# A change to a kernel

A Trainium2 kernel in Tile. Each change is traced through the code before it is run; then its result is given, and at the end why.

## The inputs

From the reference program:

~~~python
kernel_name = 'mk_gps_d1_gnn_r16_56a22f'
~~~

The reference program's inputs, by name, type and shape:

~~~text
x: float32 [3125, 256]
src: int32 [103125]
dst: int32 [103125]
edge_attr_5: float32 [103125, 5]
node_type_19: int32 [3125]
L0_gnn_Wk: float32 [19, 256, 192]
L0_gnn_bk: float32 [19, 192]
L0_gnn_Wq: float32 [19, 256, 192]
L0_gnn_bq: float32 [19, 192]
L0_gnn_Wv: float32 [19, 256, 192]
L0_gnn_bv: float32 [19, 192]
L0_gnn_Wa: float32 [19, 512, 256]
L0_gnn_ba: float32 [19, 256]
L0_gnn_gamma: float32 [19, 256]
L0_gnn_beta: float32 [19, 256]
L0_gnn_w_time: float32 [32]
L0_gnn_b_time: float32 [32]
L0_mix_wq: float32 [256, 256]
L0_mix_bq: float32 [256]
L0_mix_wk: float32 [256, 256]
L0_mix_bk: float32 [256]
L0_mix_wv: float32 [256, 256]
L0_mix_bv: float32 [256]
L0_mix_wo: float32 [256, 256]
L0_mix_bo: float32 [256]
L0_ffn_gate_w: float32 [256, 16]
L0_ffn_gate_b: float32 [16]
L0_ffn_w1: float32 [16, 256, 512]
L0_ffn_b1: float32 [16, 512]
L0_ffn_w2: float32 [16, 512, 256]
L0_ffn_b2: float32 [16, 256]
L0_ffn_gamma: float32 [256]
L0_ffn_beta: float32 [256]
~~~

## The kernel

This version passes the check below. Parts that the changes do not touch are left out, as marked.

~~~python
import math
from contextlib import ExitStack, nullcontext
import concourse.bass as bass
import concourse.tile as tile
from concourse import mybir
from concourse.bass import IndirectOffsetOnAxis
from concourse.masks import make_identity
from concourse._compat import with_exitstack
F32 = mybir.dt.float32
I32 = mybir.dt.int32
AF = mybir.ActivationFunctionType
OP = mybir.AluOpType
AX = mybir.AxisListType
PSUM = bass.MemoryType.PSUM
DRAM = bass.MemoryType.DRAM
P = 128
D = 256
TD = 32
GH = 4
DK = (D - TD) // GH
PROJ = D - 2 * TD
# ... lines 22 to 31 left out
KC = 4 * CAP
VC = KC + PROJ
QC = VC + PROJ
ROW = QC + DK
WC = ROW - KC
TAILH = PROJ - 3 * DK
# ... lines 38 to 40 left out
KEEP = PROJ + 2 * TD
# ... lines 42 to 46 left out
def bc(ap, axis, n):
    u = ap.unsqueeze(axis)
    shape = list(u.shape)
    shape[axis] = n
    return u.to_broadcast(shape)
def slots_of_blocks(N, E, NB):
    mean = E / N - 1.0
# ... lines 54 to 56 left out
    slots = []
    for i in range(NB):
        f = min(1.0 - (NB - 1 - i) * P / N, 1.0)
        f += 3.0 * math.sqrt(f * (1.0 - f) / N)
        k, c = 0, p[0]
        while k < CAP - 1 and c < f:
            k += 1
            c += p[k]
        slots.append(min(k + 1, CAP))
    slots[-1] = CAP
    return slots
@with_exitstack
def gnn_mix_moe_kernel(ctx: ExitStack, tc: tile.TileContext, a, out):
    nc = tc.nc
    N = a["x"].shape[0]
    E = a["src"].shape[0]
    T = a["L0_gnn_Wk"].shape[0]
# ... lines 74 to 80 stand in the diff
    rows = [P] * FULL + ([TAIL] if TAIL else [])
    NTR = len(rows)
    FC = F // P
    INV_SQRT_DK = 1.0 / math.sqrt(DK)
    slots = slots_of_blocks(N, E, NT)
    JS = (N - T) // P + T
    dram = ctx.enter_context(tc.tile_pool(name="dram", bufs=1, space=DRAM))
    table = dram.tile([NP + (2 + JS) * P, ROW], F32, name="table")
    xkeep = dram.tile([NP, D], F32, name="xkeep")
    JT = (2 * N - NE) // P + NE
    DZ = D + 2
    zbuf = dram.tile([(JT + 2) * P, DZ], F32, name="zbuf")
# ... lines 93 to 98 stand in the diff
    gbuf = dram.tile([T, 2 * DZ], F32, name="gbuf")
    recs = dram.tile([P * EW + LIST, 4], F32, name="recs")
    ends = dram.tile([P * LR, ET], F32, name="ends")
    order = dram.tile([NP, 4], F32, name="order")
    kept = [dram.tile([P, EDGE * c], F32, name=f"kept{i}") for i, c in enumerate(slots)]
    merged = [dram.tile([NP + P, SROW], F32, name=f"merged{d}") for d in range(2)]
    const = ctx.enter_context(tc.tile_pool(name="const", bufs=1))
    ident = const.tile([P, P], F32, name="ident")
    make_identity(nc, ident)
    ones = const.tile([P, P], F32, name="ones")
    nc.vector.memset(ones, 1.0)
    one_c = ones[:, 0:1]
    eps_c = const.tile([P, 1], F32, name="eps_c")
    nc.vector.memset(eps_c, EPS)
    before = const.tile([P, P], F32, name="before")
    nc.gpsimd.affine_select(before, ones, pattern=[[-1, P]], compare_op=OP.is_gt, fill=0.0, base=0,
# ... lines 115 to 126 left out
    live = const.tile([P, 1], F32, name="live")
    nc.vector.tensor_scalar(live, pcol, float(TAIL), None, op0=OP.is_lt)
# ... lines 129 to 133 left out
    owner_s = const.tile([1, JS], I32, name="owner_s")
    sel_s = const.tile([T, JS], F32, name="sel_s")
    bad = const.tile([P, 5], F32, name="bad")
    nc.vector.memset(bad, 0.0)
    zero = const.tile([P, WC], F32, name="zero")
    nc.vector.memset(zero, 0.0)
    ordt = const.tile([P, NT, 4], F32, name="ordt")
    stats = ctx.enter_context(tc.tile_pool(name="stats", bufs=1))
    type_p = stats.tile([P, NT], I32, name="type_p")
    if NP > N:
# ... lines 144 to 147 left out
    if TAIL:
        nc.gpsimd.dma_start(type_p[:TAIL, FULL:], nt_in[FULL * P:].unsqueeze(1))
    first = ctx.enter_context(ExitStack())
    right = first.enter_context(ExitStack())
    ep = right.enter_context(tc.tile_pool(name="eprep", bufs=1, side="right"))
    e2 = right.enter_context(tc.tile_pool(name="eprep2", bufs=2, side="right"))
    ps_c = right.enter_context(tc.tile_pool(name="ps_c", bufs=1, space=PSUM, side="right"))
    def load_rows(eng, dst, src, size, width, c0, c1):
        full = max(size - c1, -1) // width + 1
        for p0, p1 in ((0, full // 16 * 16), (full // 16 * 16, full)):
            if p1 > p0:
                eng.dma_start(dst[p0:p1, :], bass.AP(tensor=src.tensor, offset=src.offset + p0 * width + c0,
                                                     ap=[[width, p1 - p0], [1, c1 - c0]]))
        n = size - full * width - c0
        if n > 0:
            eng.dma_start(dst[full:full + 1, :n], bass.AP(tensor=src.tensor, offset=src.offset + full * width + c0,
                                                          ap=[[width, 1], [1, n]]))
    idx = ep.tile([P, EW + 1], I32, name="idx")
    nc.vector.memset(idx, N)
    load_rows(nc.sync, idx, a["dst"], E, EW, 0, EW + 1)
    turned = first.enter_context(tc.tile_pool(name="turned", bufs=1))
    normed = ExitStack()
    XN = normed.enter_context(tc.tile_pool(name="normed", bufs=1, side="right")).tile([P, NT, DX], F32, name="XN")
    XNT = turned.tile([P, 2, NP], F32, name="XNT")
    GROUP = 6
    groups = [(t, min(GROUP, FULL - t)) for t in range(0, FULL, GROUP)] + ([(FULL, 1)] if NP > N else [])
    if NP > N:
        nc.vector.memset(XN[:, FULL, :], 0.0)
    home_i = stats.tile([P, NT], I32, name="home_i")
    nc.gpsimd.iota(home_i, pattern=[[P, NT]], base=0, channel_multiplier=1)
    nc.vector.tensor_copy(XN[:, :, D], home_i)
    for i, (t, n) in enumerate(groups):
        eng = nc.sync if i % 2 == 0 else nc.scalar
        if t < FULL:
            eng.dma_start(XN[:, t:t + n, :D], a["x"][t * P:(t + n) * P, :].rearrange("(t p) d -> p t d", p=P))
        elif TAIL:
            eng.dma_start(XN[:TAIL, FULL, :D], a["x"][FULL * P:, :])
    mw = first.enter_context(tc.tile_pool(name="mixw", bufs=1))
    wqkv = mw.tile([P, 2, 3, D], F32, name="wqkv")
    for i, k in enumerate(("wq", "wk", "wv")):
# ... lines 188 to 197 stand in the diff
    nc.vector.tensor_scalar(bq1, bqc, 1.0, None, op0=OP.add)
    heads = mw.tile([P, P // MD], F32, name="heads")
    nc.gpsimd.affine_select(heads, ones[:, :P // MD], pattern=[[-MD, P // MD]], compare_op=OP.is_ge,
                            fill=0.0, base=0, channel_multiplier=1)
    nc.gpsimd.affine_select(heads, heads, pattern=[[MD, P // MD]], compare_op=OP.is_ge,
                            fill=0.0, base=MD - 1, channel_multiplier=-1)
    state = mw.tile([P, 2, P + P // MD], F32, name="state")
    zp = first.enter_context(tc.tile_pool(name="zero", bufs=1))
    none = ep.tile([P, ROW], F32, name="none")
    nc.gpsimd.memset(none, -1.0)
# ... lines 208 to 213 stand in the diff
    nc.gpsimd.dma_start(recs[P * EW:, :], zero[:LIST, :4])
    wp = first.enter_context(tc.tile_pool(name="wproj", bufs=1))
    w = wp.tile([P, T, 2, WC], F32, name="w")
    def transposed(dst, src, pool, name):
        p = pool.tile([P, 2, P], F32, name=name)
        for c in range(2):
            nc.tensor.transpose(p[:, c, :], src[:, c * P:(c + 1) * P], ident)
        nc.scalar.copy(dst, p)
    def running(gp, src, n, shape, name):
        dst, step = gp.tile(shape, F32, name=name), 1
        while step <= n:
            nc.vector.tensor_copy(dst[:, :step], src[:, :step])
            nc.vector.tensor_tensor(dst[:, step:], src[:, step:], src[:, :n + 1 - step], OP.add)
            src, dst, step = dst, src, 2 * step
        return src
    def sorted_rows(gp, ps_r, pick, K, J):
        S3 = [P, NT, K]
# ... lines 231 to 234 left out
        nc.tensor.matmul(total.rearrange("p t e -> p (t e)"), ones, pv, start=True, stop=True)
        run = gp.tile([P, NT + 1, K], F32, name="run0")
        nc.vector.memset(run[:, 0, :], 0.0)
        nc.vector.tensor_copy(run[:, 1:, :], total)
        run = running(gp, run, NT, [P, NT + 1, K], "run1")
        sa = gp.tile([P, K + 1], F32, name="tiles0")
# ... lines 241 to 245 left out
        sa = running(gp, sa, K, [P, K + 1], "tiles1")
# ... lines 247 to 250 left out
        done = gp.tile([P, J, K], F32, name="done")
        nc.vector.tensor_tensor(done, bc(sa[:, 1:], 1, J), bc(iota, 2, K), OP.is_le)
        own = gp.tile([P, J], F32, name="own")
        nc.vector.tensor_reduce(own, done, AX.X, OP.add)
        nc.vector.tensor_scalar(own, own, float(K - 1), None, op0=OP.min)
        base = gp.tile(S3, F32, name="base")
        nc.vector.tensor_tensor(base, run[:, :NT, :], rank, OP.add)
        start = gp.tile([P, K], F32, name="start")
        nc.vector.tensor_scalar(start, sa[:, :K], float(P), None, op0=OP.mult)
        nc.vector.tensor_tensor(base, base, bc(start, 1, NT), OP.add)
        return base, own
    def row_of(gp, hots, base, K, far, dst):
        at = gp.tile([P, NT, K], F32, name="at")
        nc.vector.tensor_tensor(at, hots, base, OP.mult)
        ra = gp.tile([P, NT], F32, name="ra")
        nc.vector.tensor_reduce(ra, at, AX.X, OP.add)
        if NP > N:
# ... lines 268 to 272 left out
    def scatter_rows(buf, idx, src, group):
        i = nc.gpsimd.indirect_dma_start(out=buf[:, :], out_offset=IndirectOffsetOnAxis(ap=idx, axis=0),
                                         in_=src, in_offset=None)
# ... lines 276 to 281 left out
    def owner_of(eng, stage, owner, j, most):
        with tc.issue_after(last[eng, stage, j - 2]) if j > 1 else nullcontext():
            return getattr(nc, eng).value_load(owner[0:1, j:j + 1], min_val=0, max_val=most - 1)
# ... lines 285 to 291 left out
    nc.vector.tensor_reduce(bad[:, 0:1], down, AX.X, OP.max)
    ps = ps_c.tile([P, LR, P], F32, name="ps_first")
    for r in range(LR):
        nc.tensor.transpose(ps[:, r, :], nf[:, r * ET:r * ET + 1].to_broadcast([P, P]), ident)
    firsts = ep.tile([P, LR * P], F32, name="firsts")
    nc.scalar.copy(firsts, ps.rearrange("p r q -> p (r q)"))
    node_i = ep.tile([P, NT], I32, name="node_i")
    nc.gpsimd.iota(node_i, pattern=[[P, NT]], base=0, channel_multiplier=1)
    rec = ep.tile([P, NT, 4], F32, name="rec")
    node = rec[:, :, 0]
# ... lines 302 to 308 stand in the diff
    row_i = ep.tile([P, NT], I32, name="row_i")
# ... lines 310 to 319 stand in the diff
        nc.vector.tensor_copy(type_f, type_p)
        nc.vector.tensor_scalar(gtype, type_f, 0.0, None, op0=OP.max)
        pick = gp.tile([P, NT, T], F32, name="pick")
        nc.vector.tensor_tensor(pick, bc(type_f, 2, T), bc(seq[:, :T], 1, NT), OP.is_equal)
        base, own = sorted_rows(gp, ps_r, pick, T, JS)
        row_of(gp, pick, base, T, JS * P, stype_f)
        nc.vector.tensor_copy(stype, stype_f)
        nc.vector.tensor_copy(owner_s, own[0:1, :])
        nc.vector.tensor_scalar(sel_s, own[:T, :], pcol[:T], None, op0=OP.is_equal)
    mv = stats.tile([P, NT, 2], F32, name="mv_x")
    rs = stats.tile([P, NT], F32, name="r_x")
    with tc.tile_pool(name="ps_t", bufs=2, space=PSUM) as ps_t:
        for g0, gn in groups:
# ... lines 333 to 337 left out
            nc.scalar.activation(rs[:, gs], mv[:, gs, 1], AF.Sqrt, bias=eps_c)
            nc.vector.reciprocal(rs[:, gs], rs[:, gs])
            for t in range(g0, g0 + gn):
                nc.vector.tensor_scalar(XN[:, t, :D], XN[:, t, :D], mv[:, t, 0:1], rs[:, t:t + 1],
                                        op0=OP.subtract, op1=OP.mult)
                transposed(XNT[:, :, t * P:(t + 1) * P], XN[:, t, :D], ps_t, "pt")
# ... lines 344 to 347 left out
    nc.vector.scalar_tensor_tensor(start[:, :NT], row, float(ET), within, op0=OP.mult, op1=OP.add)
# ... lines 349 to 353 left out
    ps = ps_c.tile([P, NT], F32, name="ps_next")
    nc.tensor.matmul(ps, shift[:, 0, :], start[:, :NT], start=True, stop=False)
    nc.tensor.matmul(ps, shift[:, 1, :], start[:, 1:], start=False, stop=True)
    deg = ep.tile([P, NT], F32, name="deg")
    nc.vector.tensor_tensor(deg, ps, start[:, :NT], OP.subtract)
    if NP > N:
        nc.vector.tensor_scalar(deg[:, FULL:], deg[:, FULL:], live, None, op0=OP.mult)
    over = ep.tile([P, 2, NT], F32, name="over")
    nc.vector.tensor_scalar(over[:, 0, :], deg, float(CAP), None, op0=OP.is_gt)
    nc.vector.tensor_scalar(over[:, 1, :], deg, 0.0, None, op0=OP.is_lt)
    nc.vector.tensor_reduce(bad[:, 1:2], over.rearrange("p k t -> p (k t)"), AX.X, OP.max)
# ... lines 365 to 370 stand in the diff
        kind = gp.tile([P, NT], F32, name="kind")
        nc.vector.tensor_copy(kind, rec[:, :, 2])
        pick = gp.tile([P, NT, K], F32, name="pick")
        nc.vector.tensor_tensor(pick, bc(kind, 2, K), bc(seq[:, :K], 1, NT), OP.is_equal)
        run = gp.tile([P, NT + 1, K], F32, name="run0")
        nc.vector.memset(run[:, 0, :], 0.0)
        nc.vector.tensor_copy(run[:, 1:, :], pick)
        run = running(gp, run, NT, [P, NT + 1, K], "run")
        ps = ps_d.tile([P, K], F32, name="ps_tot")
        nc.tensor.matmul(ps, ones, run[:, NT, :], start=True, stop=True)
        tot = gp.tile([P, K + 1], F32, name="tot0")
        nc.vector.memset(tot[:, 0:1], 0.0)
        nc.vector.tensor_copy(tot[:, 1:], ps)
        tot = running(gp, tot, K, [P, K + 1], "tot")
        place = gp.tile([P, NT], F32, name="place")
        step = 512 // K
        for t0 in range(0, NT, step):
            n = min(step, NT - t0)
            pr = ps_d.tile([P, step, K], F32, name="pr", bufs=1)
# ... lines 390 to 396 stand in the diff
        place_i = ep.tile([P, NT], I32, name="place_i")
        nc.vector.tensor_copy(place_i, place)
    normed.close()
    wb = ep.tile([P, 2, TD], F32, name="wb")
    for i, k in enumerate(("w_time", "b_time")):
        s = a[f"L0_gnn_{k}"]
        nc.scalar.dma_start(wb[:, i, :], bass.AP(tensor=s.tensor, offset=s.offset, ap=[[0, P], [1, TD]]))
    most = ep.tile([P, 4], F32, name="most")
    QT = EW // 4
    for q in range(4):
# ... lines 407 to 414 stand in the diff
        rc = e2.tile([P, QT, 4], F32, name="rc")
        nc.vector.tensor_copy(rc[:, :, 0], ri)
        for k, c in ((1, 1), (2, 0), (3, 2)):
            nc.scalar.activation(rc[:, :, k], raw[:, :, c], AF.Ln, bias=one_c)
        nc.vector.tensor_reduce(most[:, q:q + 1], rc[:, :, 1:], AX.XY, OP.max, apply_absolute_value=True)
        nc.scalar.dma_start(recs[:P * EW, :].rearrange("(p t) c -> p t c", t=EW)[:, q * QT:(q + 1) * QT, :], rc)
    def load_w(dst, src, eng):
        for c in range(2):
            eng.dma_start(dst[:, :, c, :], src[:, c * P:(c + 1) * P, :].rearrange("t p o -> p t o"))
    def fold(dst, src):
        nc.vector.tensor_tensor(dst, src[..., :DK], src[..., DK:2 * DK], OP.add)
# ... lines 426 to 455 stand in the diff
    nc.vector.tensor_scalar(top[:, 0:1], top[:, 0:1], top[:, 1:2], top[:, 2:3], op0=OP.mult, op1=OP.add)
    nc.vector.tensor_scalar(bad[:, 4:5], top[:, 0:1], 2.0 * HALF_TURN, None, op0=OP.is_gt)
# ... lines 458 to 463 stand in the diff
    ps_kv = mix_ps.enter_context(tc.tile_pool(name="ps_kv", bufs=2, space=PSUM))
    acc = [ps_s.tile([P, 512], F32, name=f"acc{c}") for c in range(2)]
    VB = 3
    vs = [ms.tile([P, 2, P + 1], F32, name=f"v{i}", bufs=1) for i in range(VB)]
    for v in vs:
# ... lines 469 to 484 stand in the diff
    for c in range(2):
        nc.vector.tensor_tensor(
            state[:, c, :P].rearrange("p (h e) -> p h e", e=MD),
            acc[c][:, :P].rearrange("p (h e) -> p h e", e=MD), bc(heads, 2, MD), OP.mult)
        nc.vector.tensor_scalar(state[:, c, P:], heads, acc[c][:, P:P + 1], None, op0=OP.mult)
    mix_ps.close()
    right.close()
    wb2 = first.enter_context(tc.tile_pool(name="bias", bufs=1))
    mx = first.enter_context(tc.tile_pool(name="mix", bufs=2))
    ord_i = const.tile([P, 3, NT], I32, name="ord_i")
    counts = const.tile([P, NT, 2], F32, name="counts")
    minus = const.tile([P, NT], F32, name="minus")
    def ordered():
        for k, c in enumerate((0, 1, 3)):
            nc.vector.tensor_copy(ord_i[:, k, :], ordt[:, :, c])
        full = wb2.tile([P, NT], F32, name="full")
        nc.vector.tensor_scalar(minus, ordt[:, :, 0], -1.0, None, op0=OP.mult)
        nc.vector.tensor_scalar(counts[:, :, 1], ordt[:, :, 2], 2.0, None, op0=OP.mult)
        for i, c in enumerate(slots):
            nc.vector.tensor_scalar(counts[:, i, 0:1], counts[:, i, 1:], -2.0 * c, None, op0=OP.add)
        nc.vector.tensor_scalar(full, counts[:, :, 0], 0.0, None, op0=OP.is_gt)
        nc.vector.tensor_reduce(bad[:, 2:3], full, AX.X, OP.max)
    consts = const.tile([P, 2], F32, name="consts")
# ... lines 508 to 514 stand in the diff
        G = work[i, "G"] = bp.tile([P, 4 * CAP], F32, name="G", bufs=4)
        gather_rows(G[:, :4 * c], recs, ord_i[:, 1, i:i + 1])
    def compare_list(i):
        c, h = slots[i], slots[i] // 2
        deg = ordt[:, i, 2:3]
        g = work[i, "G"][:, :4 * c].rearrange("p (s c) -> p s c", c=4)
        KT = work[i, "KT"] = bp.tile([P, EDGE * CAP], F32, name="KT", bufs=3)
        k = KT[:, :3 * c].rearrange("p (m s) -> p s m", m=3)
        V = work[i, "V"] = bp.tile([P, CAP], F32, name="V")
        nc.vector.tensor_scalar(V[:, :c], seq[:, :c], deg, None, op0=OP.is_lt)
        nc.vector.scalar_tensor_tensor(k[:, :, 0], g[:, :, 0], spare, V[:, :c], op0=OP.subtract, op1=OP.mult)
        nc.scalar.activation(k[:, :, 0], k[:, :, 0], AF.Identity, bias=spare)
        nc.scalar.activation(k[:, :, 2], V[:, :c], AF.Identity, bias=consts[:, 1:], scale=-NEG)
# ... lines 528 to 541 left out
    def finish_list(i):
        c, h = slots[i], slots[i] // 2
        G, KT, V, (q1, q2) = (work.pop((i, n)) for n in ("G", "KT", "V", "q"))
# ... lines 545 to 554 left out
        nc.scalar.activation(k[:, :, 1], twin[:, :c], AF.Identity, bias=minus[:, i:i + 1], scale=-TWIN)
# ... lines 556 to 558 left out
        nc.scalar.activation(R[:, :c], key[:, :c], AF.Identity, bias=consts[:, 0:1])
        for m in range(3):
            nc.scalar.copy(R[:, (m + 1) * CAP:(m + 1) * CAP + c], own[:, :, 2 - m, 0])
        nc.sync.dma_start(kept[i], KT[:, :EDGE * c])
        work[i, "R"] = R
    def write_list(i):
        at = bp.tile([P, 1], I32, name="at")
        nc.gpsimd.tensor_copy(at, ord_i[:, 0, i:i + 1])
        scatter_rows(table, at, work.pop((i, "R")), "table")
    n_lists = [0]
    def lists():
        u = n_lists[0]
        n_lists[0] += 1
        blocks = list(reversed(range(NT)))
        if u + 2 < NT:
            fetch_list(blocks[u + 2])
        if 0 < u <= NT:
            finish_list(blocks[u - 1])
        if u < NT:
# ... lines 578 to 587 stand in the diff
        ps_q = ps_pool.enter_context(tc.tile_pool(name="ps_q", bufs=1, space=PSUM))
        def turn_tile(j):
            xTs[j] = mp.tile([P, 2, P], F32, name="xT", bufs=4)
            transposed(xTs[j], xrs[j][:, :D], ps_p, "ps_xt")
        def project(j):
# ... lines 593 to 608 stand in the diff
            nc.gpsimd.tensor_copy(to, tnode[:, j:j + 1])
            i = nc.gpsimd.indirect_dma_start(out=table[:, :], out_offset=IndirectOffsetOnAxis(ap=to, axis=0), in_=prow,
                                             in_offset=None, element_offset=KC)
            tc.declare_no_dep(i.ins, group="table", reason="each row and part has its own place")
            tc.add_to_no_dep_group("table", i.ins)
# ... lines 614 to 620 stand in the diff
                h = halves[u - 1]
                nc.vector.tensor_tensor(h[:, 0], h[:, 0], h[:, 1], OP.add)
            if 1 < u <= T + 1:
                nc.sync.dma_start(wsum[:, u - 2, :], halves.pop(u - 2)[:, 0])
        qTs, oTs, os, xts = {}, {}, {}, {}
        def queries(t0):
            nt = min(4, NT - t0)
            cols = slice(t0 * P, (t0 + nt) * P)
            qT = mx.tile([P, 2, 4 * P], F32, name="qT", bufs=2)
            for c in range(2):
                ps = ps_q.tile([P, 512], F32, name="ps_q")
                for i in range(2):
                    nc.tensor.matmul(ps[:, :nt * P], wqkv[:, i, 0, c * P:(c + 1) * P], XNT[:, i, cols],
                                     start=(i == 0), stop=(i == 1))
                low = mx.tile([P, 4 * P], F32, name="lowq", bufs=1)
                nc.vector.tensor_scalar(low[:, :nt * P], ps[:, :nt * P], bqc[:, c:c + 1], 0.0, op0=OP.add, op1=OP.min)
                nc.scalar.activation(low[:, :nt * P], low[:, :nt * P], AF.Exp)
                nc.vector.scalar_tensor_tensor(qT[:, c, :nt * P], ps[:, :nt * P], bq1[:, c:c + 1], low[:, :nt * P],
# ... lines 639 to 641 left out
        def mixes(t):
# ... lines 643 to 649 left out
            qT = qTs.pop(t)
# ... lines 651 to 658 left out
        def turns(t):
            oTs[t] = mx.tile([P, 2, P], F32, name="oT")
            transposed(oTs[t], os.pop(t), ps_p, "ps_xt")
        def puts(t):
            ps = ps_q.tile([P, D], F32, name="ps_y")
            oT = oTs.pop(t)
# ... lines 665 to 668 left out
        def mix(t):
            if t > 2:
                nc.sync.dma_start(xkeep[(t - 3) * P:(t - 2) * P, :], xts.pop(t - 3))
# ... lines 672 to 685 left out
        for j in range(JS):
# ... lines 687 to 690 left out
            prow = project(j)
# ... lines 692 to 701 left out
            place(j, prow)
        for u in range(JS // 2, T + 2):
# ... lines 704 to 708 left out
        ps_pool.close()
    first.close()
    nodes = table[:NP + P, :]
    def fill_rows():
        nc.sync.dma_start(abuf.rearrange("(t p) d -> p t d", p=P), bc(zero[:, :D], 1, JS + 1))
        nc.sync.dma_start(zbuf.rearrange("(t p) d -> p t d", p=P), bc(zero[:, :DZ], 1, JT + 2))
    edge_blocks(tc, a, nodes, kept, abuf, slots, ordt, ord_i, counts, bad, ident, ones, scatter_rows, gather_rows,
                fill_rows, INV_SQRT_DK)
    late = ctx.enter_context(tc.tile_pool(name="late", bufs=1))
    X = late.tile([P, NT, D], F32, name="X")
    Z = late.tile([P, NT, 2, DZ], F32, name="Z")
# ... lines 720 to 723 left out
    wout = ctx.enter_context(ExitStack())
    wp = wout.enter_context(tc.tile_pool(name="wout", bufs=1, side="right"))
    wa = wp.tile([P, T, 2 * D], F32, name="wa")
    step = 4
    for k in range(0, T, step):
        n = min(step, T - k)
        nc.sync.dma_start(wa[:, k:k + n, :], wsum[:, k:k + n, :])
    ba = wp.tile([T, D], F32, name="ba")
    nc.scalar.dma_start(ba, a["L0_gnn_ba"])
    with tc.tile_pool(name="flag", bufs=1) as fp, tc.tile_pool(name="ps_f", bufs=1, space=PSUM) as ps_f:
        any_bad = fp.tile([P, 1], F32, name="any_bad")
        nc.vector.tensor_reduce(any_bad, bad, AX.X, OP.max)
        ps = ps_f.tile([P, 1], F32, name="ps_bad")
        nc.tensor.matmul(ps, ones, any_bad, start=True, stop=True)
        general = fp.tile([1, 1], I32, name="general")
        nc.vector.tensor_scalar(general, ps[0:1, :], 0.5, None, op0=OP.is_gt)
        take = nc.values_load(general[0:1, 0:1], min_val=0, max_val=1)
# ... lines 741 to 743 left out
    op = wout.enter_context(tc.tile_pool(name="out", bufs=4, side="right"))
    def deviation(mv, rs, gs):
        nc.scalar.activation(rs[:, gs], mv[:, gs, 1], AF.Sqrt, bias=eps_c)
    def scales_of(mv, rs, ms, gs):
        nc.vector.reciprocal(rs[:, gs], rs[:, gs])
        nc.vector.scalar_tensor_tensor(ms[:, gs], mv[:, gs, 0], -1.0, rs[:, gs], op0=OP.mult, op1=OP.mult)
    def spans(n, step):
        return [(k, min(k + step, n)) for k in range(0, n, step)]
# ... lines 752 to 754 left out
    def moments(mv, t, src, name):
        st = stats.tile([P, nc.vector.BN_STATS_DIM], F32, name=f"s_{name}", bufs=4)
        nc.vector.bn_stats(st, src)
        nc.vector.bn_aggr(mv[:, t, :], st)
    QUAD = 4
    with tc.tile_pool(name="ps_out", bufs=QUAD, space=PSUM) as ps_out, tc.manual_schedule():
        mv, rs, ms = statistics(JS, "y")
        ars, yrs, agTs = {}, {}, {}
        def load(j):
            ars[j] = op.tile([P, D], F32, name="ar", bufs=2 * QUAD)
            nc.sync.dma_start(ars[j], abuf[j * P:(j + 1) * P, :])
            yrs[j] = op.tile([P, DX], F32, name="yr", bufs=4 * QUAD)
            nc.sync.dma_start(yrs[j], xbuf[j * P:(j + 1) * P, :])
        def turn(j):
            agTs[j] = op.tile([P, 2, P], F32, name="agT", bufs=2 * QUAD)
            transposed(agTs[j], ars.pop(j), ps_out, "ps_at")
        def scale_rows(t):
            gather_rows(Z[:, t].rearrange("p k d -> p (k d)"), gbuf, gtype[:, t:t + 1])
        def shift_rows(t):
            nc.vector.tensor_tensor(X[:, t, :], X[:, t, :], Z[:, t, 1, :D], OP.add)
        def write(j0, j1):
            for j in range(j0, j1):
                yo = op.tile([P, D], F32, name="yo")
                nc.scalar.activation(yo, yrs.pop(j)[:, :D], AF.Identity, bias=ms[:, j:j + 1], scale=rs[:, j:j + 1])
# ... lines 779 to 787 left out
        for i, (j0, j1) in enumerate(groups):
# ... lines 789 to 798 left out
            for j in range(j0, j1):
                kp = nc.tensor.value_load(owner_s[0:1, j:j + 1], min_val=0, max_val=T - 1)
                ps = ps_out.tile([P, D], F32, name="ps_yo")
                nc.tensor.matmul(ps, sel_s[:, j:j + 1].to_broadcast([T, P]), ba, start=True, stop=False)
                agT = agTs.pop(j)
                for c in range(2):
                    nc.tensor.matmul(ps, agT[:, c, :],
                                     wa[:, bass.ds(kp, 1), c * D:(c + 1) * D].rearrange("p t o -> p (t o)"),
# ... lines 807 to 815 left out
            scales_of(mv, rs, ms, slice(j0, j1))
# ... lines 817 to 823 left out
    wout.close()
    with tc.tile_pool(name="moec", bufs=1) as mc, tc.tile_pool(name="moew", bufs=1) as mw:
        w2 = mw.tile([P, NE, FC, D], F32, name="w2")
# ... lines 827 to 832 left out
        with tc.tile_pool(name="gate", bufs=1) as gp, tc.tile_pool(name="gate2", bufs=2) as g2, tc.tile_pool(
            name="ps_g", bufs=2, space=PSUM
        ) as ps_g, tc.tile_pool(name="ps_r", bufs=1, space=PSUM) as ps_r:
# ... lines 836 to 838 left out
            src = a["L0_ffn_gate_b"]
            nc.sync.dma_start(gbias, bass.AP(tensor=src.tensor, offset=src.offset, ap=[[0, P], [1, NE]]))
# ... lines 841 to 844 left out
            mv, rs, ms = statistics(NT, "z")
# ... lines 846 to 848 left out
            with tc.manual_schedule():
# ... lines 850 to 860 left out
                def gates(t0, t1):
                    def norm(t, k):
                        nc.scalar.activation(Z[:, t, k, :D], X[:, t, :], AF.Identity, bias=ms[:, t:t + 1],
# ... lines 864 to 877 left out
                for i, (t0, t1) in enumerate(parts):
# ... lines 879 to 882 left out
                    for t in range(t0, t1):
# ... lines 884 to 887 left out
                        if t == t0 and i > 0:
                            scales_of(mv, rs, ms, slice(*parts[i - 1]))
# ... lines 890 to 892 left out
                scales_of(mv, rs, ms, slice(*parts[-1]))
# ... lines 894 to 897 left out
            for c in range(FC):
                ps = ps_g.tile([P, NE], F32, name="ps_b1")
                nc.tensor.transpose(ps, b1r[:, c * P:(c + 1) * P], ident[:NE, :NE])
                nc.scalar.copy(b1[:, c, :], ps)
            S3 = [P, NT, NE]
            tops, hots = [], []
            for i in range(2):
                top = gp.tile([P, NT], F32, name=f"top{i}")
                nc.vector.tensor_reduce(top, L, AX.X, OP.max)
                at = gp.tile(S3, F32, name="at")
                nc.vector.tensor_tensor(at, L, bc(top, 2, NE), OP.is_equal)
                nc.vector.tensor_tensor(at, at, bc(late, 1, NT), OP.mult)
                first = gp.tile([P, NT], F32, name="first")
                nc.vector.tensor_reduce(first, at, AX.X, OP.min)
                h = gp.tile(S3, F32, name=f"h{i}")
                nc.vector.tensor_tensor(h, bc(late, 1, NT), bc(first, 2, NE), OP.is_equal)
# ... lines 914 to 924 left out
            if NP > N:
# ... lines 926 to 942 left out
            for t in range(NT):
# ... lines 944 to 946 left out
                nc.scalar.copy(gT, ps)
# ... lines 948 to 951 left out
        for i, k in enumerate(("gamma", "beta")):
            src = a[f"L0_ffn_{k}"]
            nc.scalar.dma_start(gam[:, i, :], bass.AP(tensor=src.tensor, offset=src.offset, ap=[[0, P], [1, D]]))
        with tc.tile_pool(name="moe", bufs=3) as mo, tc.tile_pool(name="ps_x", bufs=2, space=PSUM) as ps_x, tc.tile_pool(
            name="ps_h", bufs=3, space=PSUM
        ) as ps_h, tc.tile_pool(name="ps_e", bufs=3, space=PSUM) as ps_e:
            for j in range(JT):
                ep, ea, es = (owner_of(eng, "moe", owner, j, NE) for eng in ("tensor", "scalar", "sync"))
                w1 = mo.tile([P, 2, F], F32, name="w1")
                last["sync", "moe", j] = nc.sync.dma_start(w1, a["L0_ffn_w1"][bass.ds(es, 1)].rearrange("e (c p) f -> p (e c) f", p=P)).ins
                zr = mo.tile([P, DZ], F32, name="zr", bufs=4)
# ... lines 963 to 974 left out
                for f in range(FC):
                    for c in range(2):
                        nc.tensor.matmul(ps[:, f, :], w1[:, c, f * P:(f + 1) * P], zT[:, c, :], start=(c == 0), stop=(c == 1))
                    last["scalar", "moe", j] = nc.scalar.activation(hT[:, f, :], ps[:, f, :], AF.Relu,
                                                             bias=b1[:, f, bass.ds(ea, 1)]).ins
                py = ps_e.tile([P, D], F32, name="ps_e")
                for f in range(FC):
                    last["tensor", "moe", j] = nc.tensor.matmul(
                        py, hT[:, f, :], w2[:, bass.ds(ep, 1), f, :].rearrange("p e o -> p (e o)"),
# ... lines 984 to 991 left out
        with tc.tile_pool(name="fin", bufs=4) as fo, tc.tile_pool(name="ps_fin", bufs=6, space=PSUM) as ps_fin:
            mv, rs, ms = statistics(NT, "f")
            LN = 3
            parts = spans(NTR, LN)
            with tc.manual_schedule():
# ... lines 997 to 1016 left out
                def close(t0, t1):
                    for t in range(t0, t1):
                        n = rows[t]
                        y = fo.tile([P, D], F32, name="yn")
                        nc.scalar.activation(y, Z[:, t, 0, :D], AF.Identity, bias=ms[:, t:t + 1], scale=rs[:, t:t + 1])
                        nc.vector.tensor_tensor(y, y, gam[:, 0, :], OP.mult)
                        nc.vector.tensor_tensor(y, y, X[:, t, :], OP.add)
                        nc.sync.dma_start(out[t * P:t * P + n, :], y[:n, :])
# ... lines 1025 to 1027 left out
                for i, (t0, t1) in enumerate(parts):
# ... lines 1029 to 1032 left out
                    for t in range(t0, t1):
                        z = Z[:, t, 0, :D]
                        nc.vector.tensor_tensor(z, z, sums.pop(t), OP.add)
                        moments(mv, t, z, "f")
                        if t == t0 and i > 0:
                            scales_of(mv, rs, ms, slice(*parts[i - 1]))
                    if i > 0:
                        close(*parts[i - 1])
                    deviation(mv, rs, slice(t0, t1))
                scales_of(mv, rs, ms, slice(*parts[-1]))
                close(*parts[-1])
def edge_blocks(tc, a, table, kept, abuf, slots, ordt, ord_i, counts, bad, ident, ones, scatter_rows, gather_rows,
                between, scale):
    nc = tc.nc
    one_c = ones[:, 0:1]
    pieces, chunks = {}, []
    line = list(reversed(range(len(slots))))
# ... lines 1050 to 1055 left out
    with ExitStack() as ctx:
        one = ctx.enter_context(tc.tile_pool(name="e1", bufs=1))
        two = ctx.enter_context(tc.tile_pool(name="e2", bufs=2))
        keepp = ctx.enter_context(tc.tile_pool(name="ekeep", bufs=9))
        rowp = ctx.enter_context(tc.tile_pool(name="erow", bufs=AHEAD + 1))
        psa = ctx.enter_context(tc.tile_pool(name="ps_a", bufs=1, space=PSUM))
        psu = ctx.enter_context(tc.tile_pool(name="ps_u", bufs=5, space=PSUM))
        pt = psa.tile([P, P], F32, name="pt")
        nc.tensor.matmul(pt[:, 0:1], ones, bad[:, 4:5], start=True, stop=True)
        fair = one.tile([P, 1], F32, name="fair")
        nc.vector.tensor_scalar(fair, pt[:, 0:1], 0.5, 0.5, op0=OP.is_lt, op1=OP.mult)
        w3 = one.tile([P, TD], F32, name="w3")
        b3 = one.tile([P, TD], F32, name="b3")
        for dst, k in ((w3, "w_time"), (b3, "b_time")):
            s = a[f"L0_gnn_{k}"]
            nc.scalar.dma_start(dst, bass.AP(tensor=s.tensor, offset=s.offset, ap=[[0, P], [1, TD]]))
# ... lines 1072 to 1098 left out
        def origins(i):
# ... lines 1100 to 1104 left out
            nc.scalar.copy(tail[:, :TAILH], query[:, :TAILH])
            nc.scalar.activation(tail[:, TAILH:].rearrange("p (d j) -> p d j", d=2), bc(query[:, TAILH:], 1, 2),
                                 AF.Identity, bias=one_c)
# ... lines 1108 to 1113 left out
        def compare(q):
            i, s0, s1 = chunks[q]
            key = chk[q]["row"][:, :s1 - s0, :CAP]
            for s in range(s1 - s0):
                nc.scalar.activation(key[:, s, :], key[:, s, :], AF.Square, bias=chk[q]["b"]["k"][:, s0 + s, 1:2])
            nc.scalar.activation(key, key, AF.Relu, bias=one_c, scale=-1.0, accum_out=found[:, q:q + 1])
        def find(q):
# ... lines 1121 to 1128 left out
            kh = bass.AP(tensor=rowt.tensor, offset=rowt.offset + KC,
# ... lines 1130 to 1132 left out
        def angles(q, between):
# ... lines 1134 to 1138 left out
            nc.scalar.copy(lT[:6 * n, :], pt[:6 * n, :])
            keep = keepp.tile([P, CHUNK, KEEP], F32, name="keep")
            te = two.tile([P, 2, CHUNK, 2 * TD], F32, name="te")
            nc.scalar.copy(keep[:, :n, :PROJ], rowt[:, :n, VC:QC])
            between()
            for k, to in ((2, te[:, 1, :n, :]), (0, keep[:, :n, PROJ:]), (1, te[:, 0, :n, :])):
# ... lines 1145 to 1160 left out
        def logits(q):
# ... lines 1162 to 1171 left out
            nc.vector.scalar_tensor_tensor(rowt[:, :n, 6 * TD:8 * TD], keep[:, :n, PROJ:], -0.5, qf,
# ... lines 1173 to 1204 left out
        def weigh(q):
# ... lines 1206 to 1211 left out
            v1 = keep[:, :n, 3 * DK:PROJ]
            nc.vector.tensor_tensor(v1, v1, bc(b["both"][:, s0:s1, 3], 2, TAILH), OP.mult)
            vt = keep[:, :n, PROJ:].rearrange("p s (m j) -> p s m j", j=TD)
# ... lines 1215 to 1217 left out
        def sums(i):
# ... lines 1219 to 1223 left out
            nc.vector.tensor_scalar(ag[:, PROJ + TD:], es, -2.0, counts[:, i, 1:], op0=OP.mult, op1=OP.add)
        def take(i):
            nc.scalar.copy(blk[i]["ag"][:, :PROJ + TD], blk[i]["pa"][:, :PROJ + TD])
        def finish(i):
            b = blk.pop(i)
            ag, pa = b["ag"], b["pa"]
            at = ag[:, PROJ:PROJ + TD]
            nc.vector.tensor_tensor(at, at, pa[:, PROJ + TD:], OP.add)
            nc.vector.tensor_scalar(at, at, -2.0, b["sm"][:, 6:7], op0=OP.mult, op1=OP.add)
# ... lines 1233 to 1239 left out
        for q, (i, s0, s1) in enumerate(chunks):
            ends[q] = i if s1 == slots[i] else None
        with tc.manual_schedule():
# ... lines 1243 to 1250 left out
            for q in range(n):
# ... lines 1252 to 1263 left out
                if over is not None:
                    softmax_two(over)
                    j0 = q - len(pieces[over])
                    for j in range(j0, q):
                        weigh(j)
# ... lines 1269 to 1274 left out
                at = line.index(i) + 3
                if s0 == 0 and at < len(line):
                    load(line[at])
                    blk[line[at]]["late"] = q + 4
# ... lines 1279 to 1289 left out
            for j in range(n - len(pieces[line[-1]]), n):
                weigh(j)
# ... lines 1292 to 1297 left out
def edge_tiles(tc, a, table, recs, ends, acc, abuf, stype, ident, before, spare, one_c, scatter_rows, NT, EP,
# ... lines 1299 to 1301 left out
    NP = NT * P
    with ExitStack() as ctx:
        one = ctx.enter_context(tc.tile_pool(name="g1", bufs=1))
        wk = ctx.enter_context(tc.tile_pool(name="g2", bufs=2))
        psl = ctx.enter_context(tc.tile_pool(name="ps_l", bufs=1, space=PSUM))
# ... lines 1307 to 1313 left out
        for dst, k in ((w3, "w_time"), (b3, "b_time")):
            s = a[f"L0_gnn_{k}"]
            nc.scalar.dma_start(dst, bass.AP(tensor=s.tensor, offset=s.offset, ap=[[0, P], [1, TD]]))
# ... lines 1317 to 1319 left out
        with tc.For_i(0, EP, P) as e:
            rec = wk.tile([P, 5], F32, name="rec")
            nc.sync.dma_start(rec[:, :4], recs[bass.ds(e, P), :])
            nc.sync.dma_start(rec[:, 4:], flat[bass.ds(e, P), :])
# ... lines 1324 to 1334 left out
            for k, c in enumerate((2, 1, 3)):
# ... lines 1336 to 1341 left out
            for m in range(2):
                nc.vector.tensor_copy(kv[:, :, m, :PROJ], ab[:, :, KC + m * PROJ:KC + (m + 1) * PROJ])
                nc.vector.tensor_copy(kv[:, :, m, PROJ:], te[:, 1:, :])
# ... lines 1345 to 1348 left out
            same = wk.tile([P, 2, P], F32, name="same")
            cnt = wk.tile([P, 2], F32, name="cnt")
            junk = wk.tile([P, P], F32, name="junk")
            wr = wk.tile([P, 2], I32, name="wr")
            for d in range(2):
                nc.tensor.transpose(pn[:, d, :], nf[:, d:d + 1].to_broadcast([P, P]), ident)
            for d in range(2):
                nc.vector.tensor_scalar(neg[:, d, :], pn[:, d, :], nf[:, d:d + 1], NEG, op0=OP.not_equal, op1=OP.mult)
                nc.vector.scalar_tensor_tensor(junk, pn[:, d, :], nf[:, d:d + 1], before, op0=OP.is_equal,
                                               op1=OP.mult, accum_out=cnt[:, d:d + 1])
            nc.scalar.activation(same, neg, AF.Relu, bias=one_c)
# ... lines 1360 to 1370 left out
            for d in range(2):
                pl = psl.tile([P, GH, P], F32, name="pl")
                for h in range(GH):
                    nc.tensor.transpose(pl[:, h, :], att[:, d, h:h + 1].to_broadcast([P, P]), ident)
                for h in range(GH):
                    nc.vector.tensor_tensor_reduce(junk, pl[:, h, :], neg[:, d, :], 1.0, 3.0 * NEG, OP.add, OP.max,
# ... lines 1377 to 1384 left out
            for k, old in enumerate((att, g[:, :, :GH])):
# ... lines 1386 to 1392 left out
            nc.scalar.copy(vv[:, :, :, DK], ex[:, 0])
            nc.scalar.copy(val[:, :, GH * HV:], bc(te[:, 0, :], 1, 2))
# ... lines 1395 to 1418 left out
_INS = [
    "x", "src", "dst", "edge_attr_5", "node_type_19",
    "L0_gnn_Wk", "L0_gnn_bk", "L0_gnn_Wq", "L0_gnn_bq", "L0_gnn_Wv", "L0_gnn_bv", "L0_gnn_Wa", "L0_gnn_ba",
    "L0_gnn_gamma", "L0_gnn_beta", "L0_gnn_w_time", "L0_gnn_b_time",
    "L0_mix_wq", "L0_mix_bq", "L0_mix_wk", "L0_mix_bk", "L0_mix_wv", "L0_mix_bv", "L0_mix_wo", "L0_mix_bo",
# ... lines 1424 to 1444 left out
~~~

## The check

Each version is built for the chip and then run in the instruction-level simulator with its race detector on. The run must end, and the outputs must be finite and agree with the reference within bounds. A version can fail by a data race, a semaphore race, a deadlock, NaN or inf, wrong values, a read of memory that it has not written, or a refusal by the build. The simulator fills memory that was never written with NaN and refuses most reads of bytes that still belong to an earlier tile. Tile gives a tile its slot at its first write; tiles of one tag take their slots in the order in which the code first writes them, while other ready work may be reordered; a deadlock over slots is found when the kernel is built.

## Change 1, to the kernel above

~~~diff
--- before.py
+++ after.py
@@ -74,7 +74,7 @@
     NE, _, F = a["L0_ffn_w1"].shape
     NT = N // P + 1
     NP = NT * P
-    LR = 2
+    LR = 4
     ET = -(-E // (P * LR * 2)) * 2
     EW = LR * ET
     FULL, TAIL = N // P, N % P
@@ -93,6 +93,7 @@
     ybuf = dram.tile([2 * NP + JT * P, D], F32, name="ybuf")
     DX = D + 1
     xbuf = dram.tile([(JS + 1) * P, DX], F32, name="xbuf")
+    bbuf = dram.tile([T, WC], F32, name="bbuf")
     abuf = dram.tile([(JS + 1) * P, D], F32, name="abuf")
     obuf = dram.tile([NP + (1 + JS) * P, D], F32, name="obuf")
     wsum = dram.tile([P, T, 2 * D], F32, name="wsum")
@@ -188,10 +189,10 @@
         nc.sync.dma_start(wqkv[:, :, i, :], a[f"L0_mix_{k}"].rearrange("(c p) o -> p c o", p=P))
     wo = mw.tile([P, 2, D], F32, name="wo")
     nc.sync.dma_start(wo, a["L0_mix_wo"].rearrange("(c p) o -> p c o", p=P))
-    bkv = mw.tile([1, 2, D], F32, name="bkv")
+    bkv = mw.tile([P, 2, D], F32, name="bkv")
     for i, k in enumerate(("bk", "bv")):
-        nc.scalar.dma_start(bkv[:, i, :], a[f"L0_mix_{k}"].unsqueeze(0))
-    nc.vector.tensor_scalar(bkv[:, 0, :], bkv[:, 0, :], 1.0, None, op0=OP.add)
+        src = a[f"L0_mix_{k}"]
+        nc.scalar.dma_start(bkv[:, i, :], bass.AP(tensor=src.tensor, offset=src.offset, ap=[[0, P], [1, D]]))
     bqc = mw.tile([P, 2], F32, name="bqc")
     nc.scalar.dma_start(bqc, a["L0_mix_bq"].rearrange("(c p) -> p c", p=P), allow_slow_non_contiguous=True)
     bq1 = mw.tile([P, 2], F32, name="bq1")
@@ -208,6 +209,14 @@
     blank = zp.tile([P, DX], F32, name="blank")
     nc.vector.memset(blank[:, :D], 0.0)
     nc.vector.tensor_scalar(blank[:, D:], spare, float(P), None, op0=OP.add)
+    scales = zp.tile([T, 2, DZ], F32, name="scales")
+    nc.vector.memset(scales, 0.0)
+    for i, k in enumerate(("gamma", "beta")):
+        nc.gpsimd.dma_start(scales[:, i, :D], a[f"L0_gnn_{k}"])
+    bo = zp.tile([T, D], F32, name="bo")
+    src = a["L0_mix_bo"]
+    nc.gpsimd.dma_start(bo, bass.AP(tensor=src.tensor, offset=src.offset, ap=[[0, T], [1, D]]))
+    nc.vector.tensor_tensor(scales[:, 1, :D], scales[:, 1, :D], bo, OP.add)
     nc.gpsimd.dma_start(table[NP:NP + P, :], none)
     if NP > N:
         nc.gpsimd.dma_start(table[N:NP, :], none[:NP - N, :])
@@ -302,7 +311,7 @@
     nc.vector.tensor_copy(node, node_i)
     row = ep.tile([P, NT], F32, name="row")
     for t in range(NT):
-        junk = e2.tile([P, ET], F32, name="junk")
+        junk = e2.tile([P, max(ET, LR * P)], F32, name="junk", bufs=1)
         nc.vector.tensor_scalar(junk[:, :LR * P], firsts, node[:, t:t + 1], 0.0, op0=OP.is_lt, op1=OP.add,
                                 accum_out=row[:, t:t + 1])
     nc.vector.tensor_scalar(row, row, -1.0, 0.0, op0=OP.add, op1=OP.max)
@@ -310,10 +319,10 @@
     nc.vector.tensor_copy(row_i, row)
     within = ep.tile([P, NT], F32, name="within")
     for t in range(NT):
-        er = e2.tile([P, ET], F32, name="er", bufs=4)
+        er = e2.tile([P, ET], F32, name="er", bufs=6)
         counted = gather_rows(er, ends, row_i[:, t:t + 1]).ins
-        junk = e2.tile([P, ET], F32, name="junk")
-        nc.vector.tensor_scalar(junk, er, node[:, t:t + 1], 0.0, op0=OP.is_lt, op1=OP.add,
+        junk = e2.tile([P, max(ET, LR * P)], F32, name="junk", bufs=1)
+        nc.vector.tensor_scalar(junk[:, :ET], er, node[:, t:t + 1], 0.0, op0=OP.is_lt, op1=OP.add,
                                 accum_out=within[:, t:t + 1])
     with tc.tile_pool(name="sort", bufs=1) as gp, tc.tile_pool(name="ps_r", bufs=1, space=PSUM) as ps_r:
         type_f = gp.tile([P, NT], F32, name="type_f")
@@ -365,6 +374,8 @@
     nc.vector.tensor_scalar(rec[:, :, 2], deg, 0.0, float(CAP), op0=OP.max, op1=OP.min)
     nc.vector.tensor_copy(rec[:, :, 3], stype_f)
     K = LIST
+    weigh = ExitStack()
+    wqp = weigh.enter_context(tc.tile_pool(name="wq", bufs=2))
     with tc.tile_pool(name="dsort", bufs=1, side="right") as gp, tc.tile_pool(
         name="ps_d", bufs=1, space=PSUM, side="right"
     ) as ps_d:
@@ -390,7 +401,7 @@
             flat = pr[:, :n, :].rearrange("p t k -> p (t k)")
             nc.tensor.matmul(flat, before, pick[:, t0:t0 + n, :].rearrange("p t k -> p (t k)"), start=True, stop=False)
             nc.tensor.matmul(flat, ones, run[:, t0:t0 + n, :].rearrange("p t k -> p (t k)"), start=False, stop=True)
-            at = gp.tile([P, step, K], F32, name="at", bufs=2)
+            at = gp.tile([P, step, K], F32, name="at")
             nc.vector.tensor_tensor(at[:, :n, :], pr[:, :n, :], bc(tot[:, :K], 1, n), OP.add)
             nc.vector.tensor_tensor(at[:, :n, :], at[:, :n, :], pick[:, t0:t0 + n, :], OP.mult)
             nc.vector.tensor_reduce(place[:, t0:t0 + n], at[:, :n, :], AX.X, OP.add)
@@ -407,8 +418,8 @@
         ri = e2.tile([P, QT], I32, name="ri")
         raw = e2.tile([P, QT, 5], F32, name="raw")
         if (q + 1) * QT > E % EW:
-            nc.gpsimd.memset(ri, N)
-            nc.gpsimd.memset(raw, 0.0)
+            nc.vector.memset(ri, N)
+            nc.vector.memset(raw, 0.0)
         load_rows(nc.scalar, ri, a["src"], E, EW, q * QT, (q + 1) * QT)
         load_rows(nc.scalar, raw.rearrange("p t c -> p (t c)"), a["edge_attr_5"], 5 * E, 5 * EW, 5 * q * QT,
                   5 * (q + 1) * QT)
@@ -426,30 +437,22 @@
         nc.vector.tensor_tensor(dst, dst, src[..., 2 * DK:3 * DK], OP.add)
         nc.vector.tensor_tensor(dst[..., :TAILH], dst[..., :TAILH], src[..., 3 * DK:], OP.add)
     b = wp.tile([T, WC], F32, name="b")
-    with tc.tile_pool(name="wq", bufs=2) as wqp:
-        nc.sync.dma_start(b[:, :PROJ], a["L0_gnn_bk"])
-        nc.sync.dma_start(b[:, PROJ:2 * PROJ], a["L0_gnn_bv"])
-        bq = wqp.tile([T, PROJ], F32, name="bq", bufs=1)
-        nc.sync.dma_start(bq, a["L0_gnn_bq"])
-        fold(b[:, 2 * PROJ:], bq)
-        load_w(w[:, :, :, :PROJ], a["L0_gnn_Wk"], nc.sync)
-        load_w(w[:, :, :, PROJ:2 * PROJ], a["L0_gnn_Wv"], nc.sync)
-        step = 4
-        for k in range(0, T, step):
-            n = min(step, T - k)
-            wq = wqp.tile([P, step, 2, PROJ], F32, name="wq")
-            load_w(wq[:, :n], a["L0_gnn_Wq"][k:k + n], nc.sync)
-            fold(w[:, k:k + n, :, 2 * PROJ:].rearrange("p t c o -> p (t c) o"),
-                 wq[:, :n].rearrange("p t c o -> p (t c) o"))
-    scales = zp.tile([T, 2, DZ], F32, name="scales")
-    nc.vector.memset(scales, 0.0)
-    for i, k in enumerate(("gamma", "beta")):
-        nc.sync.dma_start(scales[:, i, :D], a[f"L0_gnn_{k}"])
-    bo = zp.tile([T, D], F32, name="bo")
-    src = a["L0_mix_bo"]
-    nc.sync.dma_start(bo, bass.AP(tensor=src.tensor, offset=src.offset, ap=[[0, T], [1, D]]))
-    nc.vector.tensor_tensor(scales[:, 1, :D], scales[:, 1, :D], bo, OP.add)
-    nc.sync.dma_start(gbuf, scales.rearrange("t i d -> t (i d)"))
+    nc.sync.dma_start(b[:, :PROJ], a["L0_gnn_bk"])
+    nc.sync.dma_start(b[:, PROJ:2 * PROJ], a["L0_gnn_bv"])
+    bq = wqp.tile([T, PROJ], F32, name="bq", bufs=1)
+    nc.sync.dma_start(bq, a["L0_gnn_bq"])
+    fold(b[:, 2 * PROJ:], bq)
+    load_w(w[:, :, :, :PROJ], a["L0_gnn_Wk"], nc.sync)
+    load_w(w[:, :, :, PROJ:2 * PROJ], a["L0_gnn_Wv"], nc.sync)
+    step = 1
+    for k in range(0, T, step):
+        n = min(step, T - k)
+        wq = wqp.tile([P, step, 2, PROJ], F32, name="wq")
+        load_w(wq[:, :n], a["L0_gnn_Wq"][k:k + n], nc.sync)
+        fold(w[:, k:k + n, :, 2 * PROJ:].rearrange("p t c o -> p (t c) o"),
+             wq[:, :n].rearrange("p t c o -> p (t c) o"))
+    nc.sync.dma_start(bbuf, b)
+    weigh.close()
     top = ep.tile([P, 3], F32, name="top")
     nc.vector.tensor_reduce(top[:, 0:1], most, AX.X, OP.max)
     nc.vector.tensor_reduce(top[:, 1:], wb, AX.X, OP.max, apply_absolute_value=True)
@@ -458,6 +461,8 @@
     for t in range(NT):
         scatter_rows(order, place_i[:, t:t + 1], rec[:, t, :], "order")
     nc.gpsimd.dma_start(ordt, order.rearrange("(t p) c -> p t c", p=P))
+    nc.gpsimd.dma_start(gbuf, scales.rearrange("t i d -> t (i d)"))
+    mp = first.enter_context(tc.tile_pool(name="mproj", bufs=2))
     mix_ps = ExitStack()
     ms = right.enter_context(tc.tile_pool(name="mixs", bufs=2, side="right"))
     ps_s = mix_ps.enter_context(tc.tile_pool(name="ps_s", bufs=1, space=PSUM))
@@ -469,16 +474,17 @@
         nc.vector.memset(v[:, :, P:], 1.0)
     for t, n in enumerate(rows):
         ps = ps_kv.tile([P, 512], F32, name="ps_kv")
-        nc.tensor.matmul(ps, ones[0:1, :], bkv.rearrange("p i d -> p (i d)"), start=True, stop=False)
         for c in range(2):
-            nc.tensor.matmul(ps, XNT[:, c, t * P:(t + 1) * P], wqkv[:, c, 1:3, :], start=False, stop=(c == 1))
+            nc.tensor.matmul(ps, XNT[:, c, t * P:(t + 1) * P], wqkv[:, c, 1:3, :], start=(c == 0), stop=(c == 1))
+        k = ms.tile([P, D], F32, name="k")
+        nc.vector.tensor_tensor(k, ps[:, :D], bkv[:, 0, :], OP.add)
         low = ms.tile([P, D], F32, name="low")
-        nc.vector.tensor_scalar(low, ps[:, :D], -1.0, 0.0, op0=OP.add, op1=OP.min)
+        nc.vector.tensor_scalar(low, k, 0.0, None, op0=OP.min)
         nc.scalar.activation(low, low, AF.Exp)
-        k = ms.tile([P, D], F32, name="k")
-        nc.vector.tensor_tensor(k, ps[:, :D], low, OP.max)
         v = vs[t % VB]
-        nc.scalar.copy(v[:, :, :P], ps[:, D:].rearrange("p (c e) -> p c e", c=2))
+        nc.vector.tensor_tensor(v[:, :, :P], ps[:, D:].rearrange("p (c e) -> p c e", c=2),
+                                bkv[:, 1, :].rearrange("p (c e) -> p c e", c=2), OP.add)
+        nc.vector.scalar_tensor_tensor(k, k, 1.0, low, op0=OP.add, op1=OP.max)
         for c in range(2):
             nc.tensor.matmul(acc[c][:, :P + 1], k[:n, c * P:(c + 1) * P], v[:n, c, :],
                              start=(t == 0), stop=(t == NTR - 1))
@@ -508,7 +514,6 @@
     nc.vector.memset(consts[:, 0:1], -1.0)
     nc.vector.memset(consts[:, 1:], NEG)
     bp = first.enter_context(tc.tile_pool(name="bprep", bufs=2, side="right"))
-    mp = first.enter_context(tc.tile_pool(name="mproj", bufs=2, side="right"))
     work = {}
     def fetch_list(i):
         c = slots[i]
@@ -578,10 +583,13 @@
             compare_list(blocks[u])
         if 1 < u <= NT + 1:
             write_list(blocks[u - 2])
-    xrs, xTs = {}, {}
+    xrs, xTs, biases = {}, {}, {}
     def load_tile(j):
-        xrs[j] = mp.tile([P, DX], F32, name="xr", bufs=4)
+        xrs[j] = mp.tile([P, DX], F32, name="xr", bufs=5)
         nc.sync.dma_start(xrs[j], xbuf[j * P:(j + 1) * P, :])
+        biases[j] = mp.tile([P, WC], F32, name="bias", bufs=4)
+        ks = nc.sync.value_load(owner_s[0:1, j:j + 1], min_val=0, max_val=T - 1)
+        nc.sync.dma_start(biases[j], bbuf[bass.ds(ks, 1), :].to_broadcast([P, WC]))
     with tc.manual_schedule():
         ps_pool = ExitStack()
         ps_p = ps_pool.enter_context(tc.tile_pool(name="ps_p", bufs=2, space=PSUM))
@@ -593,16 +601,15 @@
             kp = nc.tensor.value_load(owner_s[0:1, j:j + 1], min_val=0, max_val=T - 1)
             ps = ps_p.tile([P, 512], F32, name="ps")
             xT = xTs.pop(j)
-            nc.tensor.matmul(ps[:, :WC], sel_s[:, j:j + 1].to_broadcast([T, P]), b, start=True, stop=False)
             for c in range(2):
                 nc.tensor.matmul(ps[:, :WC], xT[:, c, :], w[:, bass.ds(kp, 1), c, :].rearrange("p t o -> p (t o)"),
-                                 start=False, stop=(c == 1))
+                                 start=(c == 0), stop=(c == 1))
             far = mp.tile([P, 1], F32, name="far")
             xr = xrs.pop(j)
             nc.vector.tensor_scalar(far, xr[:, D:], float(NP + P), float(j * P), op0=OP.is_ge, op1=OP.mult)
             nc.vector.tensor_tensor(tnode[:, j:j + 1], far, xr[:, D:], OP.add)
-            prow = mp.tile([P, WC], F32, name="prow", bufs=4)
-            nc.scalar.copy(prow, ps[:, :WC])
+            prow = mp.tile([P, WC], F32, name="prow", bufs=3)
+            nc.vector.tensor_tensor(prow, ps[:, :WC], biases.pop(j), OP.add)
             return prow
         def place(j, prow):
             to = mp.tile([P, 1], I32, name="to", bufs=3)
@@ -614,7 +621,7 @@
         halves = {}
         def sum_weights(u):
             if u < T:
-                h = halves[u] = mp.tile([P, 2, 2 * D], F32, name="h", bufs=3)
+                h = halves[u] = mp.tile([P, 2, 2 * D], F32, name="h", bufs=2)
                 nc.sync.dma_start(h.rearrange("p i (c o) -> p i c o", c=2),
                                   a["L0_gnn_Wa"][u].rearrange("(i c p) o -> p i c o", i=2, p=P))
             if 0 < u <= T:
~~~

### Trace

1. The diff, hunk by hunk.
 - `LR` 2→4: alters `ET`, `ends`, `ps_first`, `firsts`.
 - New DRAM tile `bbuf [T, WC]`.
 - `bkv` grows from one partition to P, loaded with a stride-0 source.
 - `scales` and `bo` are built earlier, on the gpsimd queue.
 - `junk` becomes `max(ET, LR*P)` wide with one slot; `er` 4→6 slots.
 - Pool `wq` opens earlier through `weigh`; `at` in `dsort` goes to one slot.
 - `ri`/`raw` memsets move from gpsimd to vector.
 - `Wq` is loaded with step 1; `bbuf` is written; `weigh.close()`.
 - The `gbuf` write moves; `mp` moves from right to left and opens earlier.
 - The k/v bias is added on vector instead of by a matmul.
 - `xr` 4→5, new `bias` with 4 slots, `prow` 4→3, `h` 3→2; projection bias is added on vector.

2. `LR = 4`. `ET = -(-E // (P * LR * 2)) * 2` stays even and `EW = 4*ET`, so `QT = EW // 4 = ET` is exact. `ps_first` is 4·128·4 = 2048 B per partition, one PSUM bank. Each transpose writes 128 columns of it and nothing accumulates. `firsts` is `LR * P` = 512 wide and `junk[:, :LR * P]` fits `max(ET, 512)`. The later use takes `junk[:, :ET]`, matching `er`. Position is `row*ET + within`, which does not depend on LR. The making of `nf`, `shift` and `ends` is in lines left out.

3. Single-slot `junk` and `at`. Each `junk` is only written by one vector instruction, so a slot frees after that instruction. `at` is written, multiplied and reduced on vector inside one trip. The next trip's first write follows the reduce, so no cycle arises.

4. `scales` early. `memset(scales, 0.0)` precedes both DMAs into `[:, i, :D]`, and the add reads `bo` after its DMA. The two spare columns keep 0. `gbuf` is written from it before the `zp` pool closes with `first.close()`. All parts of the tile have a writer before the read.

5. `b` and `bbuf`. Columns 0..191 come from `bk`, 192..383 from `bv`, and `fold(b[:, 2 * PROJ:], bq)` fills 56 more: DK = (256−32)/4 = 56, WC = 440. All of `b` is written before `dma_start(bbuf, b)`. Later reads of `bbuf` go through the tile, so Tile orders them. `ks` has bounds 0..T−1, and `own` was clipped by `float(K - 1)` with K = T. The read `[1, WC]` broadcast to `[P, WC]` repeats a source, which the Trainium skill allows (a destination may not repeat). The memory side is sound.

6. Pool nesting. On the left, `wq` opens after `wp`, `weigh.close()` runs before `mp` opens, and `wb2` and `mx` come after `mp`. On the right, `normed` closes before `ms` opens, and `right.close()` precedes `bp`. Stack order holds. The space total cannot be formed, since tiles of several pools are not given.

7. k and v. Old: PSUM held x+1, then max(x+1, exp(min(x,0))). New: `k` = x, `low` = exp(min(x,0)), then `(k + 1) max low`. The values agree. Each vector instruction has at most one PSUM input, as the Trainium skill's PSUM page requires. `start=(c == 0)` replaces the bias matmul as opener, so clearing still happens.

8. Projection. `start=(c == 0)` again opens the group, and `prow` = PSUM + bias has one PSUM input. `xr` and `bias` of tile j are both loaded in `load_tile(j)` and popped in `project(j)`. The earlier `xr` had 4 slots with the same lifetime, apart from the add coming slightly later than the `xr` reads. Four `bias` slots therefore cover the same lookahead. `prow` is returned and given to `place(j, prow)` in the same trip, so 3 slots suffice.

9. `h` with two slots. Does `sum_weights` keep three alive? The call at u first does `h = halves[u] = mp.tile(...)` and `nc.sync.dma_start(h...)`. It then adds halves u−1, and only then does `nc.sync.dma_start(wsum[:, u - 2, :], halves.pop(u - 2)[:, 0])`.
 - u=0: load h0 into slot 0.
 - u=1: load h1 into slot 1, add h0.
 - u=2: load h2 needs the slot of h0, but h0's last reader is the `wsum[:, 0, :]` store, written after this load on the same sync queue.
 - Middle u: h[u] against h[u−2], the same shape.
 - Last u=T+1: only a store.
 The live count at the load is 3, exactly the old `bufs=3`.

10. Can the store overtake the load? The function is defined and called inside `with tc.manual_schedule():`. If that keeps written order, sync holds the h2 load waiting for the slot, and the store that frees the slot stands behind it. If ready work may still pass, the h0 store is ready after the u=1 add and the cycle opens. The printed code fits written order: `G` has `bufs=4` and `fetch_list(blocks[u + 2])` comes before `finish_list(blocks[u - 1])`, which is exactly four live. Likewise `mix` stores `xts.pop(t - 3)` first. T ≥ 3 is needed, and the old `step = 4` over T suggests it.

11. Weighing. Values, writers, banks and nesting close. The one open place is the third live `h` against two slots, with its release behind the waiting load on sync. Under written order this is met at u=2 on every schedule, and the build would find it. The doubt is whether the manual schedule lets the store go ahead. The forecast is a slot deadlock, held with moderate confidence.

Verdict before the run: it deadlocks (chance of passing: 42 in 100).

### Result

The version deadlocked.

~~~text
DeadlockException: Deadlock detected!
Tile h_1961 (needed by I-1962, InstDMACopy from kernel.py::625) is waiting for a slot of tag 'h' (without tag= or offset=, a tile's tag is its name) of pool 'mproj' (bufs=2); all of that tag's slots are held by h_1702, h_1838.
If the tiles on a line above must be live at the same time, raise bufs= for their tag or give some of them another tag.
  line 1448, in kernel: with _tile.TileContext(nc) as tc:
~~~

## Trying a fix

Step 9 found it: `h_1961` fits its third load, with `h_1702` and `h_1838` holding both slots of `mproj`; step 10's written order holds. A repair can put the `wsum` store before the load that reuses its slot, keeping `bufs=2`.

~~~diff
--- before.py
+++ after.py
@@ -621,4 +621,6 @@
         halves = {}
         def sum_weights(u):
+            if 1 < u <= T + 1:
+                nc.sync.dma_start(wsum[:, u - 2, :], halves.pop(u - 2)[:, 0])
             if u < T:
                 h = halves[u] = mp.tile([P, 2, 2 * D], F32, name="h", bufs=2)
@@ -628,6 +630,4 @@
                 h = halves[u - 1]
                 nc.vector.tensor_tensor(h[:, 0], h[:, 0], h[:, 1], OP.add)
-            if 1 < u <= T + 1:
-                nc.sync.dma_start(wsum[:, u - 2, :], halves.pop(u - 2)[:, 0])
         qTs, oTs, os, xts = {}, {}, {}, {}
         def queries(t0):
~~~

At call u the store of half u−2 now comes first; its add was written in call u−1. The load of half u then waits only for earlier work, and two halves are live. Both edge calls, T and T+1, still store. No space is added. The left risk is a second fault behind the first: the four `bias` slots against left-out calls of `load_tile`, or a race in lines not printed. Chance of passing: 85 in 100.

The patched version passed the check.

The run confirms that storing first breaks the cycle with `bufs=2`, and that the four `bias` slots, a risk named before the run, are enough; the patched version was not run on a chip. It cures the fault and keeps every line of the change; it moves only the store, which the change had not touched. From the call with u=2 on, each load stands behind the store that frees its slot. The lines that call `sum_weights` are left out; that u rises by one from 0 to T+1 is read from its body. The try's "both slots of `mproj`" are those of "tag 'h'" in that pool. No other printed place needs mending.

## Why change 1 failed

The deciding rule comes from the written order in `sum_weights` together with the message: tiles that must be live together need that many slots, and a store that frees a slot cannot stand behind the load that waits for it on one queue kept in written order. The passing kernel had the same order, protected by `bufs=3`. With the store first, only u−1 and u are live.

On a chip. The build stops while the instructions are being ordered, so no program exists and nothing reaches a chip.

The trace in hindsight. Step 9 decided it: "The live count at the load is 3" against two slots, with the releasing store behind the load on sync. The recount agrees, at u=2 and in a middle trip.

Step 10 left two doubts, whether the manual schedule lets the store pass and whether T ≥ 3. The deadlock settles both: a third `h` was requested and the store did not go ahead. Its T came from a guess about `step = 4`.

Step 8's verdict on the `bias` slots compares them with the earlier `xr` slots, over loop lines left out. The first run stopped at `h` and did not settle it; the patched version passed with four `bias` slots, which bears it out. It also passed with the rest of the change in place, including the space total that step 6 could not form.

To carry over. When a change lowers `bufs` for a tag or puts the last access of its tiles later, count the tiles live at each new first write. An earlier tile counts when its last access can run only after that write, through a chain of waits or, as here inside `tc.manual_schedule()`, because it is written behind it on the same queue.
